# A change to a kernel

A Trainium2 kernel in raw Bass. Each change is traced through the code before it is run; then its result is given, and at the end why.

## The inputs

From the reference program:

~~~python
kernel_name = 'mk_decoder_postln_d2_seqx_r8_7ba2c5'
~~~

The reference program's inputs, by name, type and shape:

~~~text
x: float32 [4, 256, 128]
ctx_512: float32 [4, 1601, 64]
L0_attn_Wq: float32 [128, 128]
L0_attn_bq: float32 [128]
L0_attn_Wk: float32 [128, 128]
L0_attn_bk: float32 [128]
L0_attn_Wv: float32 [128, 128]
L0_attn_bv: float32 [128]
L0_attn_Wo: float32 [128, 128]
L0_attn_bo: float32 [128]
L0_xattn_Wk: float32 [128, 128]
L0_xattn_bk: float32 [128]
L0_xattn_Wq: float32 [128, 128]
L0_xattn_bq: float32 [128]
L0_xattn_Wv: float32 [128, 128]
L0_xattn_bv: float32 [128]
L0_xattn_Wck: float32 [64, 128]
L0_xattn_bck: float32 [128]
L0_xattn_Wcq: float32 [128, 128]
L0_xattn_bcq: float32 [128]
L0_xattn_Wcv: float32 [64, 128]
L0_xattn_bcv: float32 [128]
L0_xattn_Wp: float32 [128, 128]
L0_xattn_bp: float32 [128]
L0_ffn_Wg: float32 [8, 128]
L0_ffn_W1: float32 [8, 256, 128]
L0_ffn_b1: float32 [8, 256]
L0_ffn_W2: float32 [8, 256, 128]
L0_ffn_b2: float32 [8, 256]
L0_ffn_W3: float32 [8, 128, 256]
L0_ffn_b3: float32 [8, 128]
L1_attn_w_in: float32 [128, 256]
L1_attn_b_in: float32 [256]
L1_attn_w_gx: float32 [8, 32, 16]
L1_attn_b_gx: float32 [128]
L1_attn_w_ga: float32 [8, 32, 16]
L1_attn_b_ga: float32 [128]
L1_attn_a_real_param: float32 [128]
L1_attn_a_imag_param: float32 [128]
L1_attn_w_out: float32 [256, 128]
L1_attn_b_out: float32 [128]
L1_xattn_Wq: float32 [128, 128]
L1_xattn_bq: float32 [128]
L1_xattn_Wk: float32 [64, 128]
L1_xattn_bk: float32 [128]
L1_xattn_Wv: float32 [64, 128]
L1_xattn_bv: float32 [128]
L1_ffn_w1_w: float32 [512, 128]
L1_ffn_w1_s: float32 [512]
L1_ffn_w2_w: float32 [512, 128]
L1_ffn_w2_s: float32 [512]
L1_ffn_h1_w: float32 [512, 512]
L1_ffn_h1_s: float32 [512]
L1_ffn_h2_w: float32 [512, 512]
L1_ffn_h2_s: float32 [512]
L1_ffn_w3_w: float32 [128, 512]
L1_ffn_w3_s: float32 [128]
~~~

## The kernel

This version passes the check below. Parts that the changes do not touch are left out, as marked.

~~~python
from contextlib import ExitStack
import numpy as np
import concourse.bass as bass
from concourse import mybir
ALU = mybir.AluOpType
ACT = mybir.ActivationFunctionType
AX = mybir.AxisListType
F32 = mybir.dt.float32
BF16 = mybir.dt.bfloat16
F32R = mybir.dt.float32r
U32 = mybir.dt.uint32
NB, TQ, C = 4, 256, 128
T = NB * TQ
H, HD = 16, 8
TK, CC = 1601, 64
NKT = (TK + 127) // 128
KLAST = TK - 128 * (NKT - 1)
NG = H // 4
NU = NB * NG
NST = NKT + 2
ROWS = 6 * HD
KROWS = ROWS + 2
GROUP = 64
VW = HD + 1
E, DFF = 8, 256
HID = 512
CH = 512
NCH = T // CH
EPS = 1e-5
SCALE = float(np.float32(1.0 / np.sqrt(HD)))
KPART = (0, 0, 0, 1, 1, 2)
QPART = (0, 1, 2, 0, 1, 0)
SLOTS = 4
HALVES, TURN = 15, -1
P_RING, S2_RING = 4, 3
S1_LEAD = 7
# ... lines 37 to 41 left out
def columns_of(tensor, widths):
    at, views = 0, []
    for w in widths:
        views.append(tensor[:, at:at + w])
        at += w
# ... lines 47 to 57 left out
def decoder_program(nc, a, out):
    persistent = ExitStack()
    with persistent:
        def keep(name, shape, dt=F32):
            return persistent.enter_context(nc.sbuf_tensor(name, shape, dt))
# ... lines 63 to 65 left out
        def sems(stack, *names):
            made = [sem_owner[0].enter_context(nc.semaphore(n)) for n in names]
            if sem_owner[0] is first_sems:
                first_named.extend(made)
            return made
# ... lines 71 to 74 left out
        ctx_t = keep("ctx_t", [128, NB, TK])
        col = {n: biases[:, i:i + 1] for i, n in enumerate(BIAS_COLUMNS)}
        kc_scr = nc.dram_tensor("kc_scr", [3, NB, 128, TK], BF16).ap()
        xs_scr = {n: nc.dram_tensor(f"{n}_scr", [NB, 6, 128, TQ], BF16).ap() for n in ("ks", "qs", "qc")}
        exp_scr = nc.dram_tensor("exp_scr", [E, 2, 128, 3 * DFF], F32).ap()
        comb_scr = nc.dram_tensor("comb_scr", [E, T], F32).ap()
        def ln_parts(stack, tag, psum_c, psum_v, r_ready, apart=False, buffers=None):
            sq, lnv, rstd = buffers or [stack.enter_context(nc.sbuf_tensor(f"{tag}_{n}", [C, T], F32)) for n in ("sq", "ln", "rstd")]
            centred, squared, var_ready, lnv_ready, rstd_ready, x_ready = sems(
# ... lines 84 to 114 left out
        persistent.enter_context(slots_scope)
        def slot(name, shape, dt):
            return slots_scope.enter_context(nc.sbuf_tensor(name, shape, dt))
        kc = [slot(f"kc{s}", [128, 2, TK], BF16) for s in range(SLOTS)]
        ks = [slot(f"ks{s}", [128, 2, TQ], BF16) for s in range(SLOTS)]
        qq = [slot(f"qq{s}", [128, 2, 2, TQ], BF16) for s in range(SLOTS)]
# ... lines 121 to 123 left out
        persistent.enter_context(outputs_scope)
        def held(scope, name, shape, dt=F32):
            return scope.enter_context(nc.sbuf_tensor(name, shape, dt))
# ... lines 127 to 146 left out
        with ExitStack() as st:
            prob = held(st, "prob", [128, P_RING, 4, TQ])
            with ExitStack() as parts_scope:
                proj_w = held(parts_scope, "proj_w", [128, a["proj_w"].shape[1]])
                hi, mid, low = (held(parts_scope, n, [C, 2, TK], BF16) for n in ("hi", "mid", "low"))
# ... lines 152 to 154 left out
            below = held(st, "below", [128, (4 * 3 * TK + 4 * 2 * CH + 4 * a["proj_w"].shape[1] + 128) // 4 - 2 * 9 * DFF])
            vst = held(st, "vst", [128, NB, NG, NKT, 4 * VW])
            vss = held(st, "vss", [128, NB, NG, 2, 4 * VW])
            pm = held(st, "pm", [128, 2, 4, 2, 4])
            nm = held(st, "nm", [128, 2, 2, 4])
            mrow = [held(st, f"mrow{s}", [16, 2, 128], BF16) for s in range(SLOTS)]
            ps = st.enter_context(nc.psum_tensor("ps1", [128, 8, 512], F32))
            s1 = ps[:, 4:8, :].rearrange("p (n e) k -> p n e k", e=2)
            s2 = ps[:, 0:S2_RING, :]
            o_ps = ps[:, S2_RING, :]
# ... lines 165 to 167 left out
            o_chan = kt
            (ld_qk, ld_att, ld_bias, ld_base, ld_proj, ones_set, filled, masks_cast) = sems(
                st, "ld_qk", "ld_att", "ld_bias", "ld_base", "ld_proj", "ones_set", "filled", "masks_cast")
            ld_x = sems(st, "ld_x0", "ld_x1")
# ... lines 172 to 177 stand in the diff
                 "qk", "qk_sb", "ksq", "qsq", "ksum", "ksum_sb", "v", "v_sb", "s", "e1", "p", "o", "rden", "otok", "t", "ochan",
                 "wo", "r")])
            (j_ps, j_hi, j_rem, j_mid, c_low, x_low, v_ps, v_sb, v_act) = sems(
                st, "j_ps", "j_hi", "j_rem", "j_mid", "c_low", "x_low", "v_ps", "v_sb", "v_act")
            slot_in = sems(st, *[f"slot_in{s}" for s in range(SLOTS)])
            self_in = sems(st, *[f"self_in{s}" for s in range(SLOTS)])
            max_in = sems(st, *[f"max_in{s}" for s in range(SLOTS)])
            X_KINDS = ("qc", "qs", "ks")
            x_out = {n: sems(st, *[f"{n}_out{b}" for b in range(NB)]) for n in X_KINDS}
            SLOT_INC, SELF_INC, MAX_INC = 16 * 8, 16 * 4, 16 * 4
            (den_in, den_done, s1_ready, s1_read, pm_done, nm_ready, m1_done, mrow_ready, s2_ready, exp_done, av_done,
             o_zero, o_copied) = sems(st, "den_in", "den_done", "s1_ready", "s1_read", "pm_done", "nm_ready",
                                               "m1_done", "mrow_ready", "s2_ready", "exp_done", "av_done", "o_zero", "o_copied")
            rden_in = persistent.enter_context(nc.semaphore("rden_in"))
            (raw_split,) = sems(st, "raw_split")
            groups = [("kc", 0), ("qc", 0), ("qs", 0), ("ks", 0), ("qc", 1), ("qs", 1), ("ks", 1), ("kc", 1), ("kc", 2), ("kc", 3)]
            wx = {"ks": wx_ks, "qs": wx_qs, "qc": wx_qc}
            x_bias = {"ks": "bks", "qs": "bqs", "qc": "bqc"}
            pieces = []
            for gi, (kind, n) in enumerate(groups):
# ... lines 198 to 204 stand in the diff
                if kind == "kc":
                    return [buf[:, n % 2, c0:c0 + w] for buf in (hi, mid, low)]
                if kind == "ks":
                    return [xk[:, part, c0:c0 + w] for part in range(3)]
# ... lines 209 to 215 stand in the diff
                return (x_low if low_on_dve(j) else c_low), sum(low_on_dve(i) == low_on_dve(j) for i in range(j + 1))
# ... lines 217 to 223 stand in the diff
                else:
                    engine.wait_ge(v_act, n - DVE_VALUES + 1)
            by_chunk = ps[:, 4:8, :].rearrange("p (c k) n -> p c k n", k=2)
            pe_ln, pe_ln2, act_ln, act_ln2, dve_ln, x_ready = ln_parts(st, "ln1", by_chunk[:, :, 0], by_chunk[:, :, 1], g_r,
                                                                       buffers=(qsq, *ln1_buffers))
            s1_order = []
            for m in range(NU):
# ... lines 231 to 233 left out
                s1_order += [(m, i) for i in range(1, HALVES)]
            s1_order.append((NU - 1, TURN))
            s1_at = {what: n for n, what in enumerate(s1_order)}
            def wait_s1_free(engine, n):
                if n < 2:
                    engine.wait_ge(x_ready, n + 1)
                    return
                m, i = s1_order[n - 2]
                if i == TURN:
# ... lines 243 to 261 stand in the diff
                        sp.wait_ge(j_mid, j + 1)
                        sp.wait_ge(*lows(j))
                        q = slice(b * TQ, (b + 1) * TQ)
                        if kind == "ks":
                            for part, r0, copies in ((0, 0, 3), (1, 3, 2), (2, 5, 1)):
                                sp.dma_start(xs_scr[kind][b, r0:r0 + copies].rearrange("r p t -> p r t"),
                                             xk[:, part:part + 1, q].to_broadcast([C, copies, TQ])).then_inc(x_out[kind][b], 16)
                        else:
                            for p0_, p1_, r0 in ((0, 3, 0), (1, 3, 3), (1, 2, 5)):
                                sp.dma_start(xs_scr[kind][b, r0:r0 + p1_ - p0_].rearrange("r p t -> p r t"),
                                             xq[:, p0_:p1_, ("qc", "qs").index(kind), q]).then_inc(x_out[kind][b], 16)
                    def load_split(kind, m):
                        s, b, g = m % SLOTS, m // NG, m % NG
                        if g == 0:
                            sp.wait_ge(x_out[kind][b], 16 * 3)
                        for e in range(2):
                            at, row = GROUP * e, 32 * g + 16 * e
                            dst = ks[s][at:at + ROWS] if kind == "ks" else qq[s][at:at + ROWS, ("qc", "qs").index(kind)]
                            src = xs_scr[kind][b, :, row:row + 16, :].rearrange("r (c j) t -> r c (j t)", j=2)
                            sp.dma_start(dst, src).then_inc(slot_in[s] if kind == "qc" else self_in[s], 16)
                    def max_rows(m):
                        s = m % SLOTS
                        sp.wait_ge(mrow_ready, m + 1)
                        for e in range(2):
                            for part in range(2):
                                at = GROUP * e + ROWS + part
                                sp.dma_start(qq[s][at:at + 1, :, :, :].rearrange("o k j (t q) -> o (k j t) q", t=2),
                                             mrow[s][8 * e:8 * e + 8, part, :]).then_inc(max_in[s], 16)
                    for c in range(NCH):
                        at = slice(c * CH, (c + 1) * CH)
                        sp.dma_start(X[:, at], a["x_t"][:, at]).then_inc(ld_x[c], 16)
# ... lines 293 to 307 stand in the diff
                            load_split(kind, m)
                    for m in range(NU):
                        max_rows(m)
                        n = m + SLOTS - 1
                        if m < 3:
                            for kind in X_KINDS:
# ... lines 314 to 320 stand in the diff
                            for kind in X_KINDS:
                                load_split(kind, n)
                    sp.wait_ge(o_copied, NU - 1)
                    sp.dma_start(den[:, 0, :], o_all[HD:128:32, 0:NU - 1, :]).then_inc(den_in, 16)
# ... lines 325 to 329 left out
                def _(pool):
                    for s in range(SLOTS):
                        pool.memset(kc[s][:], 1.0).then_inc(filled, 1)
                        pool.memset(ks[s][:], 1.0).then_inc(filled, 1)
                    pool.dma_start(masks_f[:], a["masks"]).then_inc(ld_masks, 16)
                    pool.wait_ge(filled, 2 * SLOTS)
                    def low_part(j):
                        wait_parts_left(pool, j)
                        pool.wait_ge(j_mid, j + 1)
                        pool.tensor_tensor(parts_of(j)[2], rem[:, j % 2, 0:pieces[j][2]], parts_of(j)[1],
                                           ALU.subtract).then_inc(c_low, 1)
                    def parts_out(b):
                        j = last_piece[groups.index(("kc", b))]
                        pool.wait_ge(j_hi, j + 1)
                        pool.wait_ge(j_mid, j + 1)
                        pool.wait_ge(*lows(j))
                        for part, src in enumerate((hi, mid, low)):
                            pool.dma_start(kc_scr[part, b], src[:, b % 2, :]).then_inc(j_out[b % 2], 16)
# ... lines 348 to 364 stand in the diff
                        if e >= 2:
                            pool.wait_ge(parts_left[r], 32 * (e // 2))
                        pool.dma_start(raw[r][:], a["wexp"][e, :, 0:3 * DFF]).then_inc(raw_in, 16)
                        pool.wait_ge(raw_in, 16 * (e + 1))
# ... lines 369 to 372 left out
                        for part, src in enumerate((raw_high[r], raw_low[r])):
                            pool.dma_start(exp_scr[e, part], src[:].bitcast(F32)).then_inc(parts_left[r], 16)
# ... lines 375 to 378 left out
                def _(pe):
                    def keys(j):
                        gi, c0, w = pieces[j]
                        kind, n = groups[gi]
                        if j >= 2:
                            pe.wait_ge(j_rem, j - 1)
                        if kind == "kc":
                            pe.wait_ge(ld_ctx[n], 16)
                            pe.matmul(ps[:, j % 2, 0:w], wck, ctx_t[:, n, c0:c0 + w], start=True, stop=True).then_inc(j_ps, 1)
                        else:
                            pe.wait_ge(x_ready, n + 1)
                            pe.matmul(ps[:, j % 2, 0:w], wx[kind], X[:, c0:c0 + w], start=True, stop=True).then_inc(j_ps, 1)
                    def values(n):
                        if n >= 2:
                            wait_values_out(pe, n - 2)
                        b, t0, count = values_order[n] if values_order[n][0] != "x" else (values_order[n][1], None, 2)
                        w = H * VW
                        if t0 is not None:
                            pe.wait_ge(ld_ctx[b], 16)
                        for i in range(count):
                            if t0 is None:
                                last = pe.matmul(ps[:, 2 + n % 2, i * w:(i + 1) * w],
                                                 X[:, (2 * b + i) * 128:(2 * b + i + 1) * 128], wv_x, start=True, stop=True)
                            else:
                                t = t0 + i
                                k = 128 if t < NKT - 1 else KLAST
                                last = pe.matmul(ps[0:k, 2 + n % 2, i * w:(i + 1) * w],
                                                 ctx_t[:, b, t * 128:t * 128 + k], wcv, start=True, stop=True)
                        last.then_inc(v_ps, 1)
# ... lines 408 to 445 left out
                    for c in range(NCH):
                        pe.wait_ge(ld_x[c], 16)
                        for i, w in enumerate((wq0, wk0)):
# ... lines 449 to 460 left out
                    keys(0)
# ... lines 462 to 465 left out
                    keys(1)
# ... lines 467 to 472 left out
                    keys(2)
# ... lines 474 to 476 left out
                    keys(3)
                    pe_ln(1)
                    values(0)
                    pe_ln2(1)
                    keys(4)
                    keys(5)
                    values(1)
                    for i in range(3):
                        keys(6 + i)
                        values(2 + i)
# ... lines 487 to 496 stand in the diff
                            done = pe.matmul(o, ident_b[rows, half, :], mask[rows, half, :].unsqueeze(1).to_broadcast([64, 2, 128]),
                                             start=False, stop=(half == 1), skip_group_check=True)
                        return done
                    def score_part(m, i, e):
                        s, n = m % SLOTS, s1_at[m, i]
                        bank = s1[:, n % 2, e, :]
                        rows = head_rows(e)
                        if i < 12:
                            jt, c = i // 3, i % 3
                            j, t = jt // 2, jt % 2
                            return pe.matmul(bank, qq[s][rows, 0, j, t * 128:(t + 1) * 128], kc[s][rows, j, c * 512:(c + 1) * 512],
                                             start=True, stop=True)
                        if i == 12:
                            for jt in range(4):
                                j, t = jt // 2, jt % 2
                                last = pe.matmul(bank[:, jt * KLAST:(jt + 1) * KLAST], qq[s][rows, 0, j, t * 128:(t + 1) * 128],
                                                 kc[s][rows, j, 1536:TK], start=(jt == 0), stop=True, skip_group_check=True)
                            return last
                        t = i - 13
                        w = 128 * (t + 1)
                        for j in range(2):
                            pe.matmul(bank[:, j * w:(j + 1) * w], qq[s][rows, 1, j, t * 128:(t + 1) * 128], ks[s][rows, j, 0:w],
                                      start=(j == 0), stop=False, skip_group_check=True)
                        diagonal = bank[:, 0:2 * w].rearrange("p (j n) -> p j n", j=2)[:, :, w - 128:w]
# ... lines 521 to 527 stand in the diff
                    def turn_maxima(m):
                        n = s1_at[m, TURN]
                        wait_s1_free(pe, n)
                        pe.wait_ge(nm_ready, m + 1)
                        pe.transpose(s1[0:16, n % 2, 0, 0:128], nm[:].rearrange("p e k i -> p (e k i)"), ident).then_inc(s1_ready, 1)
                    def scores_t(n, t, e, j):
                        s, k = n % SLOTS, 2 * (NST * n + t) + e
# ... lines 535 to 538 left out
                        if t < NKT:
                            p = 128 if t < NKT - 1 else KLAST
                            last = pe.matmul(bank[0:p, j * TQ:(j + 1) * TQ], kc[s][rows, j, t * 128:t * 128 + p], qq[s][rows, 0, j, :],
# ... lines 542 to 552 left out
                    def outputs(n, t):
                        pe.wait_ge(exp_done, 2 * (NST * n + t) + 2)
                        if t == 0:
                            pe.wait_ge(*((o_copied, n) if n else (o_zero, 1)))
                        b, g = n // NG, n % NG
# ... lines 558 to 560 left out
                        for hh in range(4):
                            last = pe.matmul(o_ps[32 * hh:32 * hh + VW, kind * TQ + q0:(kind + 1) * TQ],
                                             value[:, hh * VW:(hh + 1) * VW],
                                             prob[0:k, (NST * n + t) % P_RING, hh, q0:TQ],
                                             start=t in (0, NKT), stop=t in (NKT - 1, NST - 1))
                        last.then_inc(av_done, 1)
                    def half(h):
                        m, i = h // HALVES, h % HALVES
# ... lines 569 to 573 left out
                    def scores_and_half(g, h):
                        n, t = g // NST, g % NST
                        if t == 0:
                            pe.wait_ge(max_in[n % SLOTS], MAX_INC * (n // SLOTS + 1))
                        m, i = h // HALVES, h % HALVES
# ... lines 579 to 590 left out
                        if h == NU * HALVES:
                            turn_maxima(NU - 1)
                    pe.wait_ge(masks_cast, 1)
                    for h in range(HALVES + S1_LEAD):
# ... lines 595 to 602 stand in the diff
                    for g in range(NU * NST):
                        scores_and_half(g, g + HALVES + S1_LEAD)
                        if g >= 2:
                            outputs((g - 2) // NST, (g - 2) % NST)
                    for t in (NST - 2, NST - 1):
                        outputs(NU - 1, t)
                @block.scalar
                def _(act):
# ... lines 611 to 617 left out
                    for c in range(NCH):
                        for i, (dst, bias) in enumerate(((qt, "bq0"), (kt, "bk0"))):
                            act.wait_ge(g_qk, 2 * c + i + 1)
                            act.activation(dst[:, c * CH:(c + 1) * CH], ps[:, 4 + 2 * c + i, :], ACT.Identity,
                                           bias=col[bias]).then_inc(g_qk_sb, 1)
                    def high(j):
                        gi, c0, w = pieces[j]
                        kind, b = groups[gi]
                        act.wait_ge(j_ps, j + 1)
                        wait_parts_left(act, j)
                        if kind == "kc":
                            act.activation(parts_of(j)[0], ps[:, j % 2, 0:w], ACT.Copy).then_inc(j_hi, 1)
                        else:
                            act.activation(parts_of(j)[0], ps[:, j % 2, 0:w], ACT.Identity,
                                           bias=col[x_bias[kind]]).then_inc(j_hi, 1)
                    def middle(j):
                        act.wait_ge(j_rem, j + 1)
                        act.activation(parts_of(j)[1], rem[:, j % 2, 0:pieces[j][2]], ACT.Copy).then_inc(j_mid, 1)
                    def values(n):
                        act.wait_ge(v_ps, n + 1)
                        b, t0, count = values_order[n]
                        k = 128 if t0 + count < NKT else KLAST
                        act.activation(vst[0:k, b, :, t0:t0 + count, :], ps[0:k, 2 + n % 2, 0:count * H * VW].rearrange(
                            "p (t g n) -> p g t n", t=count, g=NG), ACT.Copy).then_inc(v_act, 1)
# ... lines 642 to 654 left out
                    high(0)
                    numerators(2)
                    middle(0)
                    numerators(3)
                    high(1)
                    turned(0)
                    middle(1)
                    act_ln(0)
                    high(2)
                    turned(1)
                    middle(2)
                    act_ln2(0)
                    high(3)
                    act_ln(1)
# ... lines 669 to 688 stand in the diff
                    for g in range(NU * NST):
                        n, t = g // NST, g % NST
                        p = KLAST if t == NKT - 1 else 128
                        q0 = 0 if t < NKT else 128 * (t - NKT)
                        w = TQ - q0
                        for e in range(2):
                            k = 2 * g + e
                            if e == 0 and g >= P_RING:
                                act.wait_ge(av_done, g - P_RING + 1)
# ... lines 698 to 705 left out
                def _(dve):
                    dve.memset(ctx_t[CC:128], 1.0).then_inc(ones_set, 1)
                    dve.memset(v0[:, :, C:C + 1], 1.0)
                    def squares(c):
                        at = slice(c * CH, (c + 1) * CH)
                        dve.wait_ge(g_qk_sb, 2 * c + 2)
                        dve.tensor_tensor(ksq[:, at], kt[:, at], kt[:, at], ALU.mult).then_inc(g_ksq, 1)
                        dve.tensor_tensor(qsq[:, at], qt[:, at], qt[:, at], ALU.mult).then_inc(g_qsq, 1)
                    def own_values(c):
                        dve.wait_ge(g_v, c + 1)
                        dve.tensor_tensor(v0[:, 4 * c:4 * c + 4, 0:C], ps[:, 2 + c, :].rearrange("p (t n) -> p t n", t=4),
                                          bv0.unsqueeze(1).to_broadcast([128, 4, C]), ALU.add).then_inc(g_v_sb, 1)
# ... lines 718 to 720 left out
                    def rest(j):
                        gi, c0, w = pieces[j]
                        kind, b = groups[gi]
                        dve.wait_ge(j_hi, j + 1)
                        if j >= 2:
                            dve.wait_ge(j_mid, j - 1)
                            dve.wait_ge(*lows(j - 2))
                        high = parts_of(j)[0]
                        if kind == "kc":
                            dve.tensor_tensor(rem[:, j % 2, 0:w], ps[:, j % 2, 0:w], high, ALU.subtract).then_inc(j_rem, 1)
                        else:
                            dve.scalar_tensor_tensor(out=rem[:, j % 2, 0:w], in0=ps[:, j % 2, 0:w], scalar=col[x_bias[kind]],
                                                     in1=high, op0=ALU.add, op1=ALU.subtract).then_inc(j_rem, 1)
                    def low_part(j):
                        dve.wait_ge(j_mid, j + 1)
                        dve.tensor_tensor(parts_of(j)[2], rem[:, j % 2, 0:pieces[j][2]], parts_of(j)[1],
                                          ALU.subtract).then_inc(x_low, 1)
                    def values(n):
                        dve.wait_ge(v_ps, n + 1)
                        if values_order[n][0] == "x":
                            b = values_order[n][1]
                            dve.tensor_tensor(vss[:, b], ps[:, 2 + n % 2, 0:2 * H * VW].rearrange(
                                "p (t g n) -> p g t n", t=2, g=NG), bv_x.rearrange("p (g n) -> p g n", g=NG).unsqueeze(
                                    2).to_broadcast([128, NG, 2, 4 * VW]), ALU.add).then_inc(v_sb, 1)
                            return
                        b, t0, count = values_order[n]
                        k = 128 if t0 + count < NKT else KLAST
                        dve.tensor_copy(vst[0:k, b, :, t0:t0 + count, :], ps[0:k, 2 + n % 2, 0:count * H * VW].rearrange(
                            "p (t g n) -> p g t n", t=count, g=NG)).then_inc(v_sb, 1)
                    def divide(b):
                        o = ps[:, 4 + b, 0:2 * (C + 1)].rearrange("p (i n) -> p i n", i=2)
                        dve.wait_ge(g_o, b + 1)
                        dve.reciprocal(rden[:, 2 * b:2 * b + 2].unsqueeze(2), o[:, :, C:C + 1]).then_inc(g_rden, 1)
                        dve.wait_ge(g_rden, b + 1)
                        dve.tensor_tensor(o_tok[:, 2 * b:2 * b + 2, :], o[:, :, 0:C],
                                          rden[:, 2 * b:2 * b + 2].unsqueeze(2).to_broadcast([128, 2, C]),
# ... lines 757 to 770 left out
                    rest(0)
                    divide(1)
                    rest(1)
# ... lines 774 to 776 left out
                    rest(2)
                    residual(1)
                    dve_ln(0)
                    rest(3)
                    values(0)
                    dve_ln(1)
                    rest(4)
                    rest(5)
                    low_part(4)
                    values(1)
                    rest(6)
                    low_part(5)
                    values(2)
                    low_part(6)
                    for i in range(2):
                        rest(7 + i)
                        values(3 + i)
# ... lines 794 to 801 stand in the diff
                        banks = s1[:, n % 2, :, :]
                        if i < 12:
                            jt, c = i // 3, i % 3
                            dve.tensor_reduce(pm[:, m % 2, c, :, jt], banks, AX.X, ALU.max).then_inc(s1_read, 1)
                        elif i == 12:
# ... lines 807 to 814 left out
                    def combine(m):
                        dve.wait_ge(s1_read, HALVES * (m + 1))
                        dve.tensor_reduce(nm[:, :, 0, :], pm[:, m % 2].rearrange("p c e i -> p e i c"), AX.X, ALU.max,
                                          negate=True).then_inc(nm_ready, 1)
                    def row(m):
                        n, u = s1_at[m, TURN], m % SLOTS
# ... lines 821 to 825 left out
                    for m in range(NU):
                        for i in range(HALVES):
                            reduce_half(m, i)
                            if m and i == 0:
# ... lines 830 to 839 stand in the diff
        def right(name, shape, dt=F32):
            return persistent.enter_context(nc.sbuf_tensor(name, shape, dt, side="right"))
        up_w = [[right(f"up_{part}{s}", [128, 2 * DFF], F32R) for part in ("high", "low")] for s in range(2)]
        down_w = [[right(f"down_{part}{s}", [128, DFF], F32R) for part in ("high", "low")] for s in range(2)]
        exp_bias = [right(f"exp_bias{s}", [128, 2 * (DFF // 128)]) for s in range(2)]
        up_in, down_in = ([persistent.enter_context(nc.semaphore(f"{n}_in{s}")) for s in range(2)] for n in ("up", "down"))
        sem_owner[0] = persistent
        emit_rest(nc, a, out, keep, sems, first_sems, first_named, ln_parts, X, R, ctx_t, col, o_all, (outputs_scope, slots_scope), later, rden_rows, rden_in,
                  (up_w, down_w, exp_bias, up_in, down_in, exp_scr), b3, comb_scr)
def emit_rest(nc, a, out, keep, sems, first_sems, first_named, ln_parts, X, R, ctx_t, col, o_all, scopes, later, rden_rows, rden_in, experts, b3,
# ... lines 850 to 852 left out
    def load_up(sp, e, s):
        for part in range(2):
            src = parts_of_all[part, bass.ds(e, 1), :, 0:2 * DFF].rearrange("o p n -> (o p) n")
            sp.dma_start(up_w[s][part][:].bitcast(F32), src).then_inc(up_in[s], 16)
        sp.dma_start(exp_bias[s][:], a["wexp"][bass.ds(e, 1), :, 3 * DFF:].rearrange("o p n -> (o p) n")).then_inc(up_in[s], 16)
    def load_down(sp, e, s):
        for part in range(2):
            src = parts_of_all[part, bass.ds(e, 1), :, 2 * DFF:].rearrange("o p n -> (o p) n")
            sp.dma_start(down_w[s][part][:].bitcast(F32), src).then_inc(down_in[s], 16)
    with ExitStack() as st:
        def sb(name, shape, dt=F32):
            return st.enter_context(nc.sbuf_tensor(name, shape, dt))
# ... lines 865 to 880 left out
        ps = st.enter_context(nc.psum_tensor("ps3", [128, 8, 512], F32))
        (den_in, den_done, spread_b, spreads, y2s, ys, proj, r_ready, gates, chain, expd, combs, comb_ps, comb_sb, stored) = sems(
# ... lines 883 to 885 left out
        with nc.Block() as block:
            @block.sync
            def _(sp):
                sp.dma_start(den[:, 0, :], o_all[HD:128:32, NU - 1, :]).then_inc(den_in, 16)
# ... lines 890 to 909 left out
            def _(pe):
# ... lines 911 to 919 left out
                for n in range(NU):
                    b, g = n // NG, n % NG
# ... lines 922 to 924 left out
                    last = pe.matmul(ps[:, 2 + b // 2, (b % 2) * TQ:(b % 2 + 1) * TQ], wp[:, g, :], y[:, n % 4, :],
                                     start=(g == 0), stop=(g == NG - 1))
# ... lines 927 to 952 left out
            def _(dve):
# ... lines 954 to 983 left out
                link(dve.tensor_tensor(c1[:], iota[:].rearrange("p (t e) -> p t e", t=8),
                                       idxf[:, :, 0:1].to_broadcast([128, 8, E]), ALU.is_equal))
                link(dve.tensor_tensor(c2[:], iota[:].rearrange("p (t e) -> p t e", t=8),
                                       idxf[:, :, 1:2].to_broadcast([128, 8, E]), ALU.is_equal))
# ... lines 988 to 1003 left out
    with ExitStack() as st:
        def sb(name, shape, dt=F32):
            return st.enter_context(nc.sbuf_tensor(name, shape, dt))
# ... lines 1007 to 1013 left out
        hh = [sb(f"hh_{part}", [128, 4, CH], F32R) for part in ("high", "low")]
        xa = [sb(f"x4_{part}", [C, T], F32R) for part in ("high", "low")]
        ps = st.enter_context(nc.psum_tensor("ps4", [128, 8, 512], F32))
        comb_in = sems(st, "comb_in0", "comb_in1")
        (ctx_split, x_split, full_done, high_done, ld, later_in, gv_ready, sg_done, hv_done, h_done, w3_done, out_done, r_ready) = sems(
# ... lines 1019 to 1023 left out
        with nc.Block() as block:
            @block.sync
            def _(sp):
                sp.dma_start(comb_r[:], comb_scr).then_inc(ld, 16)
                def load_comb(e, s):
                    sp.dma_start(comb_bc[s][:], comb_scr[bass.ds(e, 1), :].to_broadcast([128, T])).then_inc(comb_in[s], 16)
# ... lines 1030 to 1040 left out
            def _(pool):
                for n in LATER:
                    pool.dma_start(later[n][:], a[n]).then_inc(later_in, 16)
                for b in range(NB):
                    if TKE > TK:
                        pool.tensor_copy(ctx_2[0:CC, b, TK:], ctx_t[0:CC, b, TK - 1:])
                    pool.tensor_copy(ctx_2[0:CC, b, 0:TK], ctx_t[0:CC, b, :]).then_inc(ctx_split, 1)
# ... lines 1048 to 1050 left out
                    pool.tensor_tensor(ctx_low[:, b, 0:TK], ctx_t[0:CC, b, :], ctx_2[0:CC, b, 0:TK], ALU.subtract).then_inc(ctx_split, 1)
# ... lines 1052 to 1055 left out
            def _(pe):
# ... lines 1057 to 1066 left out
                def up(i, s, k):
# ... lines 1068 to 1071 left out
                    for m in range(2):
                        at = m * DFF + f * 128
# ... lines 1074 to 1134 left out
            def _(dve):
                dve.sem_inc(hv_done, GV_FREE)
                for c in range(NCH):
                    at = slice(c * CH, (c + 1) * CH)
                    dve.tensor_copy(xa[0][:, at], X[:, at]).then_inc(x_split, 1)
                    dve.wait_ge(x_split, 2 * c + 1)
                    dve.tensor_tensor(xa[1][:, at], X[:, at], xa[0][:, at], ALU.subtract).then_inc(x_split, 1)
# ... lines 1142 to 1171 left out
    with ExitStack() as st:
        def sb(name, shape, dt=F32):
            return st.enter_context(nc.sbuf_tensor(name, shape, dt))
# ... lines 1175 to 1183 left out
        (xh, xh_sb, gate_ps, gate_sb, spc, spe, spd, mags, nrm_out, u_ready, trig, y_ps, r_ready,
         chain, act_chain) = sems(st, "xh", "xh_sb", "gate_ps", "gate_sb", "spc", "spe", "spd", "mags",
# ... lines 1186 to 1340 left out
    with ExitStack() as st:
        def sb(name, shape, dt=F32):
            return st.enter_context(nc.sbuf_tensor(name, shape, dt))
# ... lines 1344 to 1350 left out
        qk_high, qk_low = (sb(f"qk_{part}", [2 * CC, T], F32R) for part in ("high", "low"))
# ... lines 1352 to 1362 left out
        o_ps = st.enter_context(nc.psum_tensor("o6", [128, 512], F32))
        fin = st.enter_context(nc.psum_tensor("fin6", [128, 512], F32))
        (q_ps, q_sb, qk_ps, qk_sb, s1_ready, s1_red, row_ps, row_sb, s2_ready, exp_done, av_done, o_sb, fin_ps,
         drec, att_done, r_ready, split, ffn_in, set_up, bkq_ps, bkq_sb, nm_done, row_high, qk_part) = sems(st, *[f"b6_{n}" for n in (
# ... lines 1367 to 1370 left out
        with nc.Block() as block:
# ... lines 1372 to 1388 left out
            def _(pe):
# ... lines 1390 to 1418 left out
                def scores_t(b, p):
# ... lines 1420 to 1422 left out
                    at = slice(b * TQ, (b + 1) * TQ)
# ... lines 1424 to 1437 left out
                def outputs(b, p):
# ... lines 1439 to 1444 left out
                    last.then_inc(av_done, 1)
# ... lines 1446 to 1479 left out
            def _(act):
# ... lines 1481 to 1483 left out
                for b in range(NB):
                    for p in range(PAIRS):
                        k = b * PAIRS + p
                        act.wait_ge(s2_ready, k + 1)
                        if k >= 3:
                            act.wait_ge(av_done, k - 2)
# ... lines 1490 to 1500 left out
            def _(dve):
                dve.memset(osb[:], 0.0)
                def split_qk(c):
                    at = slice(c * CH, (c + 1) * CH)
                    dve.wait_ge(qk_ps, c + 1)
                    dve.tensor_copy(qk_high[:, at], s2[:, c, :]).then_inc(qk_part, 1)
                    dve.wait_ge(qk_part, c + 1)
                    dve.tensor_tensor(qk_low[:, at], s2[:, c, :], qk_high[:, at], ALU.subtract).then_inc(qk_sb, 1)
                def maxima(b):
                    for t in range(2):
# ... lines 1511 to 1514 left out
                        if n == 0:
                            dve.wait_ge(bkq_ps, 1)
                            dve.tensor_copy(bkq[:], o_ps[:, 0:2 * NB]).then_inc(bkq_sb, 1)
# ... lines 1518 to 1521 left out
                def row(b):
                    at = slice(b * TQ, (b + 1) * TQ)
# ... lines 1524 to 1526 left out
                    dve.tensor_copy(shift[0:33, at], fin[0:33, 0:TQ]).then_inc(row_high, 1)
                    dve.wait_ge(row_high, b + 1)
                    dve.tensor_tensor(shift[32:33, at], fin[32:33, 0:TQ], shift[32:33, at], ALU.subtract).then_inc(row_sb, 1)
# ... lines 1530 to 1533 left out
                for b in range(NB):
# ... lines 1535 to 1537 left out
                    dve.wait_ge(av_done, PAIRS * (b + 1))
                    dve.tensor_copy(osb[0:CC, b % 2, :], o_ps[0:CC, 0:TQ])
                    dve.reciprocal(osb[CC:CC + 1, b % 2, :], o_ps[CC:CC + 1, 0:TQ]).then_inc(o_sb, 1)
# ... lines 1541 to 1550 left out
    with ExitStack() as st:
        def sb(name, shape, dt=F32):
            return st.enter_context(nc.sbuf_tensor(name, shape, dt))
        NM = HID // 128
        xa = [sb(f"x7_{n}", [C, T], F32R) for n in ("high", "low")]
# ... lines 1556 to 1559 left out
        place += [[sb(f"h_{part}{n}", [128, NM, CH], F32R) for part in ("high", "low")] for n in (1, 2)]
# ... lines 1561 to 1564 left out
        (x_split, full_done, high_done, g1_done, g2_done, up_ps, sg_done, ha_done, h1_ps, hb_done, h2_ps, hc_done, y_ps, r_ready, stored) = sems(
# ... lines 1566 to 1570 left out
        with nc.Block() as block:
# ... lines 1572 to 1584 left out
            def _(pe):
                def passes(o, weight, m, x, first, last):
                    high, low = (w[:, m * 128:(m + 1) * 128] for w in weight)
# ... lines 1588 to 1648 left out
            def _(dve):
                for c in range(NCH):
                    at = slice(c * CH, (c + 1) * CH)
                    dve.tensor_copy(xa[0][:, at], X[:, at]).then_inc(x_split, 1)
                    dve.wait_ge(x_split, 2 * c + 1)
                    dve.tensor_tensor(xa[1][:, at], X[:, at], xa[0][:, at], ALU.subtract).then_inc(x_split, 1)
# ... lines 1655 to 1663 left out
                def split_layer(dst, done, ready, base_count, place_read):
                    for k, (c, m) in enumerate(tiles):
# ... lines 1666 to 1668 left out
                        high, low = (part[:, m, :] for part in dst[c])
                        dve.tensor_copy(high, whole[:, k % 4, :]).then_inc(high_done, 1)
                        dve.wait_ge(high_done, base_count + k + 1)
                        dve.tensor_tensor(low, whole[:, k % 4, :], high, ALU.subtract).then_inc(done, 1)
# ... lines 1673 to 1763 left out
    for n, src in (("s1", "w1_s"), ("s2", "w2_s"), ("sh1", "h1_s"), ("sh2", "h2_s")):
# ... lines 1765 to 1780 left out
~~~

## The check

Each version is built for the chip and then run in the instruction-level simulator with its race detector on. The run must end, and the outputs must be finite and agree with the reference within bounds. A version can fail by a data race, a semaphore race, a deadlock, NaN or inf, wrong values, a read of memory that it has not written, or a refusal by the build. The simulator fills memory that was never written with NaN and refuses most reads of bytes that still belong to an earlier tile.

## Change 1, to the kernel above

~~~diff
--- before.py
+++ after.py
@@ -172,6 +172,9 @@
             ld_masks, later_in, raw_in, *parts_left = (persistent.enter_context(nc.semaphore(n)) for n in (
                 "ld_masks", "later_in", "raw_in", "parts_left0", "parts_left1"))
             j_out = [persistent.enter_context(nc.semaphore(n)) for n in ("j_out0", "j_out1")]
+            first_keys = persistent.enter_context(nc.semaphore("first_keys"))
+            (first_out,) = sems(st, "first_out")
+            KEYS_OUT = ((first_out, 48), (j_out[1], 48), (j_out[0], 48), (j_out[1], 96))
             ld_ctx = sems(st, *[f"ld_ctx{b}" for b in range(NB)])
             (g_qk, g_qk_sb, g_ksq, g_qsq, g_ksum, g_ksum_sb, g_v, g_v_sb, g_s, g_e1, g_p, g_o, g_rden, g_otok, g_t, g_ochan,
              g_wo, g_r) = sems(st, *[f"g_{n}" for n in (
@@ -198,7 +201,7 @@
                 pieces += [(gi, c0, min(512, TK - c0)) for c0 in range(0, TK, 512)] if kind == "kc" else [(gi, n * CH, CH)]
             last_piece = [max(j for j, p in enumerate(pieces) if p[0] == gi) for gi in range(len(groups))]
             is_ctx = [groups[p[0]][0] == "kc" for p in pieces]
-            FIRST_X, SECOND_X, SECOND_KEYS, LATE_KEYS = 4, 7, 10, 14
+            FIRST_X, SECOND_X, LATE_KEYS = 4, 7, 10
             def parts_of(j):
                 gi, c0, w = pieces[j]
                 kind, n = groups[gi]
@@ -209,7 +212,7 @@
                 return [xq[:, part, ("qc", "qs").index(kind), c0:c0 + w] for part in (1, 2, 0)]
             def wait_parts_left(engine, j):
                 if is_ctx[j] and groups[pieces[j][0]][1] >= 2:
-                    engine.wait_ge(j_out[groups[pieces[j][0]][1] % 2], 16 * 3)
+                    engine.wait_ge(*KEYS_OUT[groups[pieces[j][0]][1] - 2])
             def low_on_dve(j):
                 return FIRST_X <= j < SECOND_X
             def lows(j):
@@ -217,7 +220,7 @@
             ctx_values = {b: [(b, t0, min(3, NKT - t0)) for t0 in range(0, NKT, 3)] for b in range(NB)}
             values_order = [*ctx_values[0], *[("x", b) for b in range(NB)], *ctx_values[1], *ctx_values[2], *ctx_values[3]]
             DVE_VALUES = 1 + max(n for n, v in enumerate(values_order) if v[0] == "x")
-            LATE_VALUES = DVE_VALUES + 3
+            late_values = dict(zip([1, 3, 5, 7, 9, *range(11, 21)], range(DVE_VALUES, len(values_order))))
             def wait_values_out(engine, n):
                 if n < DVE_VALUES:
                     engine.wait_ge(v_sb, n + 1)
@@ -243,19 +246,22 @@
                     engine.wait_ge(mrow_ready, m + 1)
                 else:
                     engine.wait_ge(s1_read, HALVES * m + i + 1)
+            def context_loads(m):
+                s, b, g = m % SLOTS, m // NG, m % NG
+                for e in range(2):
+                    at, row = GROUP * e, 32 * g + 16 * e
+                    for part, r0, copies in ((0, 0, 3), (1, 3, 2), (2, 5, 1)):
+                        src = kc_scr[part, b, row:row + 16, :].rearrange("(c j) t -> c (j t)", j=2)
+                        yield kc[s][at + HD * r0:at + HD * (r0 + copies)], src.unsqueeze(0).to_broadcast([copies, HD, 2 * TK])
             def head_rows(e, rows=ROWS):
                 return slice(GROUP * e, GROUP * e + rows)
             with nc.Block() as block:
                 @block.sync
                 def _(sp):
                     def load_context(m):
-                        s, b, g = m % SLOTS, m // NG, m % NG
-                        for e in range(2):
-                            at, row = GROUP * e, 32 * g + 16 * e
-                            for part, r0, copies in ((0, 0, 3), (1, 3, 2), (2, 5, 1)):
-                                src = kc_scr[part, b, row:row + 16, :].rearrange("(c j) t -> c (j t)", j=2)
-                                sp.dma_start(kc[s][at + HD * r0:at + HD * (r0 + copies)],
-                                             src.unsqueeze(0).to_broadcast([copies, HD, 2 * TK])).then_inc(slot_in[s], 16)
+                        s = m % SLOTS
+                        for dst, src in context_loads(m):
+                            sp.dma_start(dst, src).then_inc(slot_in[s], 16)
                     def split_out(kind, b):
                         j = last_piece[groups.index((kind, b // 2))]
                         sp.wait_ge(j_hi, j + 1)
@@ -293,15 +299,19 @@
                     sp.dma_start(biases, a["base"][:, 3 * C:]).then_inc(ld_bias, 16)
                     sp.dma_start(att_w[:, 2 * C:], a["att_w"][:, 2 * C:]).then_inc(ld_att, 16)
                     sp.dma_start(base[:, 0:3 * C], a["base"][:, 0:3 * C]).then_inc(ld_base, 16)
+                    sp.wait_ge(j_hi, last_piece[0] + 1)
+                    sp.wait_ge(j_mid, last_piece[0] + 1)
+                    sp.wait_ge(*lows(last_piece[0]))
+                    for part, src in enumerate((hi, mid, low)):
+                        sp.dma_start(kc_scr[part, 0], src[:, 0, :]).then_inc(first_out, 16)
                     sp.wait_ge(filled, 2 * SLOTS)
-                    sp.wait_ge(j_out[0], 16 * 3)
-                    load_context(0)
                     split_out("qc", 0)
                     split_out("qs", 0)
                     load_split("qc", 0)
                     split_out("ks", 0)
                     load_split("qs", 0)
                     load_split("ks", 0)
+                    sp.wait_ge(*KEYS_OUT[0])
                     for m in (1, 2):
                         load_context(m)
                         for kind in X_KINDS:
@@ -314,7 +324,7 @@
                                 split_out(kind, m + 1)
                         if n < NU:
                             if n % NG == 0:
-                                sp.wait_ge(j_out[n // NG % 2], 16 * 3 * (n // NG // 2 + 1))
+                                sp.wait_ge(*KEYS_OUT[n // NG])
                             if m:
                                 sp.wait_ge(av_done, NST * m)
                             load_context(n)
@@ -348,17 +358,23 @@
                     for j in range(len(pieces)):
                         if not low_on_dve(j):
                             low_part(j)
-                        if j == last_piece[0]:
+                        if j == 1:
                             pool.wait_ge(ld_masks, 16)
                             pool.tensor_copy(masks_b[:], masks_f[:]).then_inc(masks_cast, 1)
                             pool.wait_ge(masks_cast, 1)
-                        if j in last_piece and is_ctx[j]:
+                        if j == last_piece[0]:
+                            pool.wait_ge(*KEYS_OUT[0])
+                            for dst, src in context_loads(0):
+                                pool.dma_start(dst, src).then_inc(first_keys, 16)
+                        elif j in last_piece and is_ctx[j]:
                             parts_out(groups[pieces[j][0]][1])
                     pool.dma_start(b3[:], a["b3"]).then_inc(later_in, 16)
                     for n in FOR_BLOCK_3:
                         pool.dma_start(later[n][:], a[n]).then_inc(later_in, 16)
-                    for s in range(2):
-                        pool.wait_ge(j_out[s], 16 * 6)
+                    for b in (2, 3):
+                        pool.wait_ge(*KEYS_OUT[b])
+                    pool.wait_ge(first_keys, 16 * 6)
+                    pool.wait_ge(av_done, NST)
                     pool.wait_ge(v_act, len(values_order) - DVE_VALUES)
                     for e in range(E):
                         r = e % 2
@@ -487,10 +503,6 @@
                     keys(9)
                     for i in range(4):
                         values(5 + i)
-                    for i in range(4):
-                        keys(SECOND_KEYS + i)
-                        if i < 3:
-                            values(DVE_VALUES + i)
                     def add_mask(o, mask, e):
                         rows = slice(GROUP * e, GROUP * (e + 1))
                         for half in range(2):
@@ -521,7 +533,9 @@
                         return add_mask(diagonal, mask_qk, e)
                     def score_wait(m, i):
                         if i == 0:
-                            pe.wait_ge(slot_in[m % SLOTS], SLOT_INC * (m // SLOTS + 1))
+                            if m == 0:
+                                pe.wait_ge(first_keys, 16 * 6)
+                            pe.wait_ge(slot_in[m % SLOTS], SLOT_INC * (m // SLOTS + 1) - (16 * 6 if m % SLOTS == 0 else 0))
                         if i == 13:
                             pe.wait_ge(self_in[m % SLOTS], SELF_INC * (m // SLOTS + 1))
                         wait_s1_free(pe, s1_at[m, i])
@@ -595,8 +609,8 @@
                         half(h)
                         if LATE_KEYS + h < len(pieces):
                             keys(LATE_KEYS + h)
-                        if LATE_VALUES + h < len(values_order):
-                            values(LATE_VALUES + h)
+                        if h in late_values:
+                            values(late_values[h])
                     pe.wait_ge(j_rem, len(pieces))
                     for n in (DVE_VALUES - 1, len(values_order) - 1):
                         wait_values_out(pe, n)
@@ -669,20 +683,16 @@
                     middle(3)
                     act_ln2(1)
                     high(4)
-                    for j in range(5, SECOND_KEYS):
+                    for j in range(5, LATE_KEYS):
                         middle(j - 1)
                         high(j)
-                    for i in range(4):
-                        middle(SECOND_KEYS + i - 1)
-                        high(SECOND_KEYS + i)
-                        if i < 3:
-                            values(DVE_VALUES + i)
-                    for i in range(len(values_order) - LATE_VALUES):
-                        if LATE_KEYS + i <= len(pieces):
-                            middle(LATE_KEYS + i - 1)
-                        if LATE_KEYS + i < len(pieces):
-                            high(LATE_KEYS + i)
-                        values(LATE_VALUES + i)
+                    for h in range(HALVES + S1_LEAD):
+                        if LATE_KEYS + h <= len(pieces):
+                            middle(LATE_KEYS + h - 1)
+                        if LATE_KEYS + h < len(pieces):
+                            high(LATE_KEYS + h)
+                        if h in late_values:
+                            values(late_values[h])
                     def copy_out(n):
                         act.wait_ge(av_done, NST * (n + 1))
                         act.activation(o_all[:, n, :], o_ps, ACT.Copy).then_inc(o_copied, 1)
@@ -794,8 +804,6 @@
                     rest(9)
                     for i in range(4):
                         values(5 + i)
-                    for i in range(4):
-                        rest(SECOND_KEYS + i)
                     def reduce_half(m, i):
                         n = s1_at[m, i]
                         dve.wait_ge(s1_ready, n + 1)
@@ -830,10 +838,10 @@
                                 row(m - 1)
                             if m == 0 and LATE_KEYS + i < len(pieces):
                                 rest(LATE_KEYS + i)
+                            if m * HALVES + i == max(late_values) + 1:
+                                dve.wait_ge(v_act, len(values_order) - DVE_VALUES)
+                                dve.memset(o_ps, 0.0).then_inc(o_zero, 1)
                         combine(m)
-                        if m == 0:
-                            dve.wait_ge(v_act, len(values_order) - DVE_VALUES)
-                            dve.memset(o_ps, 0.0).then_inc(o_zero, 1)
                     row(NU - 1)
                     dve.wait_ge(den_in, 16)
                     reciprocals(dve, den, den_part, den_done)
~~~

### Trace

1. Hunks in order.
- New semaphores `first_keys`, `first_out`; table `KEYS_OUT`.
- `LATE_KEYS` 14 to 10; `SECOND_KEYS` gone.
- `wait_parts_left` waits on `KEYS_OUT[b - 2]`.
- `LATE_VALUES` becomes the map `late_values`.
- `context_loads(m)` factored out of `load_context` (`kc_scr` to `kc[s]`).
- SP stores batch 0 of `hi/mid/low` to `kc_scr` on `first_out`; `load_context(0)` leaves SP; new wait before `m in (1, 2)`.
- SP batch wait uses `KEYS_OUT[n // NG]`.
- Pool: mask cast at `j == 1`; Pool loads `kc[0]` on `first_keys`; new tail waits.
- PE, ACT, DVE: the `SECOND_KEYS` blocks go; pieces 10 to 21 and late values follow `h`.
- `score_wait`: `first_keys` wait, `slot_in[0]` threshold less 96.
- DVE: `memset(o_ps)` moves from after `combine(0)` to index `max(late_values) + 1`.

2. Numbers. TK = 1601 gives four pieces per `kc` group: kc0 is 0-3, x groups 4-9, kc1 10-13, kc2 14-17, kc3 18-21. NKT = 13 gives five value groups per batch: `values_order` has 24 entries, `DVE_VALUES` = 9. `late_values` has 15 keys for values 9 to 23: 1→9, 3→10, 5→11, 7→12, 9→13, 11→14, up to 20→23. The `h` loops run 0 to 21, so all keys are reached. Value n uses bank `2 + n % 2`; value 23 uses bank 3, which is `o_ps`.

3. `KEYS_OUT` counts. Batch 0: three SP DMAs, `first_out` = 48. `parts_out` now runs for b = 1, 2, 3 only: `j_out[1]` 48, `j_out[0]` 48, `j_out[1]` 96. The table matches. Can batch 3's increments fill the wait `j_out[1] >= 48`? `parts_out(3)` follows Pool's `low_part(18)`, whose `wait_parts_left` waits for `KEYS_OUT[1]` itself, so the two batches are never in flight together. Overwrites of `hi[:, 0]` by pieces 14-17 wait on `first_out` 48 on ACT and Pool; `middle` follows `high` of the same piece through `j_rem`.

4. SP's new stores. They wait `j_hi >= 4`, `j_mid >= 4`, `lows(3)` = `c_low >= 4`, all writers of `[:, 0, :]`. These need loads issued earlier on SP and Pool's own `ld_masks` load, issued earlier by Pool, plus lines left out. SP reads `kc_scr[:, 0]` for m = 1, 2 after `sp.wait_ge(*KEYS_OUT[0])`; n = 3 comes later in the same stream. BF16 to BF16, no cast, legal on SP.

5. Pool's load of `kc[0]`. It follows `pool.wait_ge(filled, 8)`, which covers the memsets, and `KEYS_OUT[0]`, which covers the source. Six DMAs give 96. PE waits for `first_keys >= 96` at (0, 0). `slot_in[0]` gets 2 × 16 = 32 from `load_split("qc", 0)`; threshold 128 − 96 = 32. For m = 4: 256 − 96 = 160 = 32 + 128. For m = 12: 512 − 96 = 416. Reload of `kc[0]` at n = 4 is issued at m = 1 behind `av_done >= NST`, after PE's reads. Rows written are at + 0..47, as before. Moving the mask cast to `j == 1` needs only `ld_masks`, issued earlier by Pool.

6. Cycle through pieces 10-21? PE at h: `half(h)`, `keys(10 + h)` waiting `j_rem >= 9 + h`, meaning `rest(8 + h)`. DVE runs `reduce_half(0, i)` then `rest(10 + i)`, so `rest(8 + h)` follows `reduce_half(0, h − 2)`, fed by an earlier `half`. `rest(j)` needs `high(j)`, `middle(j − 2)`, `low_part(j − 2)`. ACT at h runs `middle(9 + h)`, `high(10 + h)`, the value; each needs PE work of the same h. `high(18)` needs `parts_out(1)`, after `low_part(13)`: earlier. `values(n)` on PE waits for ACT's value n − 2, at a smaller h. No cycle among these.

7. The moved memset. `max(late_values) + 1` = 21 = 15 + 6, so it sits after `reduce_half(1, 6)` and waits `v_act >= 15`, ACT's copy of value 23, issued by PE at h = 20. `reduce_half(1, 6)` waits `s1_ready >= s1_at[1, 6] + 1`, and that half is h = 21, inside the prologue `range(22)`. PE's value 23 precedes it. PE's `half(h)` up to 21 needs reductions two places back and the turn of m = 0 (`combine(0)`, `row(0)`), all before the memset in DVE order. The head of `s1_order` construction is left out; `if m and i == 0: row(m - 1)` shows the turn of m − 1 follows (m, 0).

8. Was the move needed, and does PE meet it? With the memset after `combine(0)`, value 23 at h = 20 would need `reduce_half(1, 3)` behind it; the new place avoids that. `outputs(0, 0)` waits `o_zero >= 1` at g = 2; by then PE issued halves 22-24, whose slot waits need `reduce_half(1, 5)` to `(1, 7)`; (1, 7) follows the memset, whose wait is already satisfiable. Bank 3: ACT's last read precedes the memset by `v_act`, PE's writes follow by `o_zero`.

9. Banks before `scores_t`. `s2` is banks 0-2. PE waits `j_rem >= 22` (banks 0, 1; `rest` follows `high`) and `wait_values_out(pe, 23)`, `v_act >= 15`, covering value 22 in bank 2. Values 9 and 10 wait `v_sb >= 8` and `>= 9` for DVE's bank reads. Halves use banks 4-7, disjoint from keys and values.

10. Removed blocks. They carried only the waits inside `keys`, `values`, `high`, `middle`, `rest`, which travel with the calls. Counter order is kept: `j_ps`, `j_hi`, `j_mid`, `j_rem` rise in j, `v_act` in n. `middle(21)` runs at h = 12 by the `<=` test.

11. Pool's tail. `raw` loads follow `KEYS_OUT[2]`, `KEYS_OUT[3]`, `first_keys`, `av_done >= 15`, `v_act >= 15`. If `raw` overlays `hi/mid/low` or `proj_w` (allocation left out), the readers must be done. Batch 0's store now belongs to SP: Pool waited `first_out` 48 at j = 3. Batch 1 is under `j_out[1] >= 96`. PE's weight reads are under `v_act` and the low parts. `av_done >= 15` needs PE, ACT, DVE and SP up to `max_rows(1)`; none waits on Pool's tail in the printed lines. SP's later batch waits depend on `parts_out`, before the tail.

12. `first_out` belongs to the `first_sems` group; its clearing is in lines left out. All 48 increments are awaited by SP, Pool and ACT. `first_keys` is persistent and used by Pool DMAs only; `first_out` by SP DMAs only. Two more semaphores is small growth.

13. Weighing. No printed line yields a certain fault; counts close and no cycle appears. The riskiest new access is Pool's DMA into `kc[0]` from `kc_scr` written by SP, closed by `pool.wait_ge(*KEYS_OUT[0])` and `pe.wait_ge(first_keys, 16 * 6)`. Next is the memset of bank 3, closed by the `v_act` wait. Residual risk is a race around the `raw` overlay or a semaphore flag on unseen lines. The forecast is a pass.

Verdict before the run: it passes the check (chance of passing: 77 in 100).

### Result

The version passed the check. It also gave the right result on a Trainium2 chip.

## Why change 1 passed

A near version deadlocked:

~~~text
DeadlockException: Deadlock detected!
simulate(): machine quiescent with 33 timeline(s) still parked — deadlock:
  core 0 I-117: parked on SemWait { wait: SyncWait { sync_type: semaphore, id: 181, ant_name: Some("mrow_ready"), wait_mode: sem_ge_imm, wait_value: Some(1), wait_reg: None }, receive_overhead_ns: 0 }
  core 0 I-4936: parked on SemWait { wait: SyncWait { sync_type: semaphore, id: 147, ant_name: Some("v_ps"), wait_mode: sem_ge_imm, wait_value: Some(20), wait_reg: None }, receive_overhead_ns: 8 }
[cut]
~~~

From that version to this one:

~~~diff
--- before.py
+++ after.py
@@ -839,8 +839,8 @@
                             if m == 0 and LATE_KEYS + i < len(pieces):
                                 rest(LATE_KEYS + i)
+                            if m * HALVES + i == max(late_values) + 1:
+                                dve.wait_ge(v_act, len(values_order) - DVE_VALUES)
+                                dve.memset(o_ps, 0.0).then_inc(o_zero, 1)
                         combine(m)
-                        if m == 0:
-                            dve.wait_ge(v_act, len(values_order) - DVE_VALUES)
-                            dve.memset(o_ps, 0.0).then_inc(o_zero, 1)
                     row(NU - 1)
                     dve.wait_ge(den_in, 16)
~~~

The weak place is DVE's `dve.wait_ge(v_act, len(values_order) - DVE_VALUES)`, that is `v_act` >= 15, which keeps `memset(o_ps)` off bank 3 until ACT has copied value 23. The rule comes from the code: each engine's stream stops at a wait, so that wait may not stand before DVE work that PE needs to reach value 23.

In the kernel before the change values 12 to 23 ran at h = 0 to 11, so the place after `combine(0)` was safe. `late_values` puts value 23 at h = 20.

In the near version the wait stood before `reduce_half(1, 0)` and `row(0)`. PE's `half(16)` is (1, 1), and `wait_s1_free` likely holds it for `s1_read` >= 16, which `reduce_half(1, 0)` gives (part of `s1_order` is left out). Value 19 belongs to h = 16, so `v_ps` stops at 19. That fits I-4936, parked on `v_ps` 20, likely ACT's `values(19)`. I-117, parked on `mrow_ready` 1, is likely SP's `max_rows(0)`, since `row(0)` never runs.

`if m * HALVES + i == max(late_values) + 1:` puts the wait after `reduce_half(1, 6)`. That reduction needs `half(21)`, which PE issues after value 23, so the wait can be met. The near version on a chip: not run.

The trace in hindsight. Steps 7 and 8 decided it: they placed the memset after `reduce_half(1, 6)` and saw the cycle that the old place would close. Step 8's `reduce_half(1, 3)` is right for h = 20; the `v_ps` 20 wait puts the first stall at h = 16.

Step 6 says that PE's `values(n)` waits for ACT's value n − 2; for n = 9 and 10 it waits on DVE's `v_sb`, as step 9 has it. Step 6 is also false in "each needs PE work of the same h": `middle(9 + h)` waits `j_rem` >= 10 + h, DVE's `rest(9 + h)`, whose PE work is from h − 1.

Steps 7, 8, 11 and 12 rested on left-out lines (`s1_order`, `scores_and_half`, the `raw` allocation, `first_sems`). The simulator run flagged no race on `raw` or `first_out`.

To carry over. When work is spread later along one engine's loop, find every wait on its final count in another engine's stream, and check that nothing behind that wait is needed to reach the last of the moved work.
